# A change to a kernel

A Trainium2 kernel in raw Bass. Each change is traced through the code before it is run; then its result is given, and at the end why.

## The inputs

The reference program's inputs, by name, type and shape:

~~~text
x: float32 [2, 64, 256]
ctx_1024: float32 [2, 1024, 256]
mask_BxS2_bf1: bool [2, 1024]
L0_xattn_ln_x_g: float32 [256]
L0_xattn_ln_x_b: float32 [256]
L0_xattn_ln_l_g: float32 [256]
L0_xattn_ln_l_b: float32 [256]
L0_xattn_qn_g: float32 [64]
L0_xattn_kn_g: float32 [64]
L0_xattn_Wq: float32 [256, 1024]
L0_xattn_Wkv: float32 [256, 2048]
L0_xattn_Wout: float32 [1024, 256]
L0_xattn_bout: float32 [256]
L0_attn_ln_scale: float32 [256]
L0_attn_ln_bias: float32 [256]
L0_attn_qkv_kernel: float32 [256, 3, 1024]
L0_attn_out_kernel: float32 [1024, 256]
L0_ffn_proj: float32 [256, 16]
L0_ffn_C1: float32 [16, 128]
L0_ffn_Win1: float32 [257, 128]
L0_ffn_Wout1: float32 [1024, 128]
L0_ffn_C2: float32 [16, 128]
L0_ffn_Win2: float32 [1025, 128]
L0_ffn_Wout2: float32 [256, 128]
~~~

## The kernel

This version passes the check below. Parts that the changes do not touch are left out, as marked.

~~~python
from contextlib import ExitStack
import concourse.bass as bass
from concourse import mybir
F32 = mybir.dt.float32
F32R = mybir.dt.float32r
BF16 = mybir.dt.bfloat16
ACT = mybir.ActivationFunctionType
ALU = mybir.AluOpType
AX = mybir.AxisListType
P = 128
BIG = 3.0e38
def perceiver_layer(nc, x, ctx, mask, ln_x_g, ln_x_b, ln_l_g, ln_l_b, qn_g, kn_g, Wq, Wkv, Wout, bout,
                    ln_scale, ln_bias, qkv_kernel, out_kernel, proj, C1, Win1, Wout1, C2, Win2, Wout2, out):
    B, M, D = x.shape
    J = ctx.shape[1]
    INNER = Wq.shape[1]
    DH = qn_g.shape[0]
    H = INNER // DH
    DC = D // P
    G = H // 2
    NT = J // P
    KW = J + M
    NB = NT + 1
    TILES = B * NT + 1
    UNITS = B * G
    FA = B * NT // 2
    QI = 2
    ITEMS_A = FA + 2
    ITEMS = TILES + 1
    R = C1.shape[1]
    E = proj.shape[1]
    O = Wout1.shape[0]
    OC = O // P
# ... lines 34 to 42 left out
    with ExitStack() as stack:
        def sb(name, shape, dt=F32):
            return stack.enter_context(nc.sbuf_tensor(name, shape, dt))
        def sem(name):
            return stack.enter_context(nc.semaphore(name))
        knT = sb("knT", [P, B, G, KW])
        xnh = sb("xnh", [P, B * NT, D], F32R)
# ... lines 50 to 60 left out
        raw = sb("raw", [P, 4, D])
        xn = sb("xn", [P, 2, D])
        xg = sb("xg", [P, D])
        xth = sb("xth", [P, 2, DC, P], F32R)
        xtl = sb("xtl", [P, 2, DC, P], F32R)
        sk = sb("sk", [P, 2, INNER])
        qbd = sb("qbd", [P, UNITS, P])
        mbias = sb("mbias", [P, B, KW], BF16)
        rows = sb("rows", [P, 3, D])
        oT = sb("oT", [P, G, P])
        xb = sb("xb", [P, D])
# ... lines 72 to 78 left out
        def early(g, at, width):
            return knT[:, 1, g, at:at + width]
# ... lines 81 to 87 left out
        wq_sb = knT[:, 1, 5:5 + DC, 0:INNER]
        mask8 = early(7, 0, B * J // 4).bitcast(mybir.dt.uint8).rearrange("p (b j) -> p b j", b=B)
        def item(n):
            return n if n < QI else n + 1
        def tile(i):
            return i if i < QI else i - 1
        st = small[:, 0:12].rearrange("p (s n) -> p s n", s=2)
        mv = small[:, 12:20].rearrange("p (s n) -> p s n", s=4)
# ... lines 96 to 108 left out
        lrs = small[:, 201:202]
        mcol = small[:, 202:203]
        b0keys = knT[:, 0, :, :].rearrange("p g n -> p (g n)")
        b1keys = knT[:, 1, :, :].rearrange("p g n -> p (g n)")
# ... lines 113 to 117 left out
        wout1T = raw[:, :, :].rearrange("p a n -> p (a n)")
        win1_sb = xn[:, 0, :].rearrange("p (c r) -> p c r", c=DC)
        wout2_sb = xn[:, 1, :].rearrange("p (c r) -> p c r", c=DC)
        wout2T = xg[:, :]
        cw = b0keys[:, 8192:8192 + 2 * R]
        proj_sb = b0keys[:, 8192 + 2 * R:8192 + 2 * R + DC * E].rearrange("p (c e) -> p c e", c=DC)
# ... lines 124 to 133 left out
        banks = stack.enter_context(nc.psum_tensor("banks", [P, 8, 512], F32))
# ... lines 135 to 147 left out
        consts = sem("consts")
        zeroed = sem("zeroed")
        lat_mv = sem("lat_mv")
        lat_rs = sem("lat_rs")
        lat_hat = sem("lat_hat")
        ln_ready = sem("ln_ready")
        lns_ready = sem("lns_ready")
        dchain = sem("dchain")
        pchain = sem("pchain")
        achain = sem("achain")
        wk_hi = sem("wk_hi")
        wk_lo = sem("wk_lo")
        wv_hi = sem("wv_hi")
        wv_lo = sem("wv_lo")
        mask_ready = sem("mask_ready")
        mv_ready = sem("mv_ready")
        rstd_ready = sem("rstd_ready")
        xhat_ready = sem("xhat_ready")
        xn_ready = sem("xn_ready")
        xnl_ready = sem("xnl_ready")
        xt_ps = sem("xt_ps")
        xth_ready = sem("xth_ready")
        xtl_ready = sem("xtl_ready")
        lnT_ready = sem("lnT_ready")
        k_ps = sem("k_ps")
        sq_ready = sem("sq_ready")
        n2_ready = sem("n2_ready")
        sd_ready = sem("sd_ready")
        rnp_ready = sem("rnp_ready")
        kn_ready = sem("kn_ready")
        kt_ps = sem("kt_ps")
        kt_ready = sem("kt_ready")
        qg_ready = sem("qg_ready")
        s_ps = sem("s_ps")
        max_ready = sem("max_ready")
# ... lines 183 to 193 left out
        o_ready = sem("o_ready")
        w_tail = {k: sem("w_" + k) for k in ("qkv", "outk", "wout", "rows2", "ffn_a", "ffn_b", "c", "bias")}
        xb_ready = sem("xb_ready")
        t_mv = sem("t_mv")
# ... lines 198 to 259 left out
        def k_banks(i):
            return 0 if i >= ITEMS_A or i % 2 == 0 else 3
        def t1_bank(n):
            return 1 if n > FA + 1 else (5 if n % 2 == 0 else 7)
        def t2_bank(i, h):
            return 2 if h == 0 else (6 if i < ITEMS_A else 0)
        block = stack.enter_context(nc.Block())
        logits_ps = banks[:, 3:6, :].rearrange("p a n -> p (a n)")[:, 0:KW]
        def row(v):
            return v.rearrange("(a d) -> a d", a=1).to_broadcast([P, D])
        def block_of(u, j):
            return sp2[:, u % 2, j * P:j * P + (P if j < NT else M)], (P if j < NT else M)
        T3 = [(0, 4), (4, 8), (8, NB)]
        @block.sync
        def _(sp):
            sp.dma_start(xb[:, :], x_rows).then_inc(w_x, 16)
            sp.dma_start(gl, row(ln_l_g)).then_inc(w_lrows, 16)
            sp.dma_start(bl, row(ln_l_b)).then_inc(w_lrows, 16)
            for k in range(B * NT):
                if k >= 4:
                    sp.wait_ge(xn_ready, k - 3)
                sp.dma_start(raw[:, k % 4, :], ctx_tiles[k]).then_inc(w_ctx[k % 4], 16)
                if k == 0:
                    sp.dma_start(rows[:, 0, :], row(ln_x_g)).then_inc(w_rows, 16)
                    sp.dma_start(rows[:, 1, :], row(ln_x_b)).then_inc(w_rows, 16)
                if k == 1:
                    sp.dma_start(wq_sb, wq_v).then_inc(w_q, 16)
                if k == 3:
                    sp.dma_start(rows[:, 2, :], row(bout)).then_inc(w_bout, 16)
                    for b in range(B):
                        sp.dma_start(mask8[:, b, :], mask[b:b + 1, :].to_broadcast([P, J])).then_inc(w_mask, 16)
                    with nc.allow_non_contiguous_dma(reason="four gain columns"):
                        for i, g in enumerate((qn_g, kn_g)):
# ... lines 293 to 312 left out
            sp.wait_ge(xt_ps, TILES)
            sp.wait_ge(xnl_ready, B * NT)
            sp.dma_start(win1_sb, Win1[0:D, :].rearrange("(c p) r -> p c r", p=P)).then_inc(w_tail["ffn_b"], 16)
            sp.dma_start(wout2_sb, Wout2.rearrange("(c p) r -> p c r", p=P)).then_inc(w_tail["ffn_a"], 16)
            with nc.allow_non_contiguous_dma(reason="two bias columns"):
                sp.dma_start(bcols[:, 0:1], Win1[D:D + 1, :].rearrange("a r -> r a")).then_inc(w_tail["bias"], 16)
                sp.dma_start(bcols[:, 1:2], Win2[O:O + 1, :].rearrange("a r -> r a")).then_inc(w_tail["bias"], 16)
            sp.dma_start(rows[:, 0, :], row(ln_scale)).then_inc(w_tail["rows2"], 16)
            sp.dma_start(rows[:, 1, :], row(ln_bias)).then_inc(w_tail["rows2"], 16)
            sp.wait_ge(out_ready, 1)
            sp.dma_start(out_rows, tail["fo"]).then_inc(stored, 16)
            sp.wait_ge(stored, 16)
        @block.gpsimd
        def _(pool):
            own = [0]
            def link(ins):
                own[0] += 1
                ins.then_inc(pchain, 1)
                pool.wait_ge(pchain, own[0])
            def rsqrt_var(mean_var, var_eps, dst, eps, scale=1.0):
                link(nc.gpsimd.tensor_scalar(var_eps, mean_var[:, 1:2], scale, eps, ALU.mult, ALU.add))
                return nc.gpsimd.tensor_tensor(dst, var_eps, mhalf[:, 0:1], ALU.pow)
            def tile_rstd(k):
                pool.wait_ge(mv_ready, k + 1)
                rsqrt_var(mv[:, k % 4, :], ve[:, k % 4:k % 4 + 1], rstd[:, k % 4:k % 4 + 1], 1e-5).then_inc(rstd_ready, 1)
            def tile_norm(k):
                pool.wait_ge(xhat_ready, k + 1)
                if k == 0:
                    pool.wait_ge(w_rows, 32)
                link(nc.gpsimd.tensor_tensor(xg[:, :], raw[:, k % 4, :], rows[:, 0, :], ALU.mult))
                if k >= 2:
                    pool.wait_ge(xt_ps, k)
                nc.gpsimd.tensor_tensor(xn[:, k % 2, :], xg[:, :], rows[:, 1, :], ALU.add).then_inc(xn_ready, 1)
                link(nc.gpsimd.tensor_tensor(xnh[:, k, :], xg[:, :], rows[:, 1, :], ALU.add))
                pool.wait_ge(xn_ready, k + 1)
                nc.gpsimd.tensor_tensor(xnl[:, k, :], xn[:, k % 2, :], xnh[:, k, :].bitcast(F32),
                                        ALU.subtract).then_inc(xnl_ready, 1)
            link(nc.gpsimd.memset(mhalf, -0.5))
            link(nc.gpsimd.memset(ident[:, :], 0.0))
            nc.gpsimd.affine_select(out=ident[:, :], in_=ident[:, :], compare_op=ALU.not_equal, fill=1.0, base=0,
                                    pattern=[[-1, P]], channel_multiplier=1).then_inc(consts, 1)
            nc.gpsimd.memset(mcol, -BIG)
            pool.wait_ge(lat_mv, 1)
            rsqrt_var(lmv, lve, lrs, 1e-10, 1.0 + 1e-5).then_inc(lat_rs, 1)
            tile_rstd(0)
            nc.gpsimd.memset(mbias[:, :, J:KW], 0.0)
            tile_norm(0)
            tile_rstd(1)
            for i in range(ITEMS):
                if i >= ITEMS_A:
                    pool.wait_ge(n2_ready, i + 1)
                    nc.gpsimd.tensor_tensor(rn[:, i % 2, :], n2[:, i % 2, :], mhalf, ALU.pow).then_inc(rnp_ready, 1)
                if i + 1 < B * NT:
                    tile_norm(i + 1)
                if i + 2 < B * NT:
                    tile_rstd(i + 2)
                if i == 1:
                    nc.gpsimd.memset(qbd[:, :, :], 0.0).then_inc(zeroed, 1)
                    pool.wait_ge(w_gain, 64)
                    link(nc.gpsimd.tensor_tensor(qg[:, 2:3], qg[:, 0:1], qg[:, 1:2], ALU.mult))
                    nc.gpsimd.tensor_scalar(qg[:, 3:4], qg[:, 2:3], DH ** -0.5, 0.0, ALU.mult, ALU.add).then_inc(qg_ready, 1)
                if i == 5:
                    pool.wait_ge(w_lat, 16 * B)
                    link(nc.gpsimd.tensor_copy(lnh[:, :, :], lat64))
                    nc.gpsimd.tensor_tensor(lnl[:, :, :], lat64, lnh[:, :, :].bitcast(F32),
                                            ALU.subtract).then_inc(lns_ready, 1)
            pool.wait_ge(w_bout, 16)
            nc.gpsimd.tensor_tensor(xb[:, :], xb[:, :], rows[:, 2, :], ALU.add).then_inc(xb_ready, 1)
            pool.wait_ge(s_ps, UNITS)
            nc.gpsimd.tensor_tensor(tail["dm"][:, 0:M], ident[:, 0:M], ident[:, M:P], ALU.subtract)
            nc.gpsimd.tensor_tensor(tail["dm"][:, M:P], ident[:, M:P], ident[:, 0:M], ALU.subtract)
            nc.gpsimd.tensor_tensor(tail["sel"], ident[:, 0:M], ident[:, M:P], ALU.add).then_inc(dsel_ready, 1)
            nc.gpsimd.iota(kk, pattern=[[1, E]], base=1, channel_multiplier=0,
                           allow_small_or_imprecise_dtypes=True).then_inc(ks_ready, 1)
            for s, (eps, scale) in enumerate(((1e-11, 1.0 + 1e-6), (1e-5, 1.0), (1e-5, 1.0))):
                pool.wait_ge(t_mv, s + 1)
                rsqrt_var(t_mvv, t_ve, t_rstd, eps, scale).then_inc(t_rs, 1)
        @block.scalar
        def _(act):
            own = [0]
            def link(ins):
                own[0] += 1
                ins.then_inc(achain, 1)
                act.wait_ge(achain, own[0])
            for h in range(2):
                act.dma_start(wraw[:, :, h * 512:(h + 1) * 512], wkv_v[:, :, h * 512:(h + 1) * 512]).then_inc(w_k[h], 16)
            def xt_high(n):
                act.wait_ge(xt_ps, n + 1)
                if n >= 2:
                    act.wait_ge(k_ps, 2 * item(n - 2) + 2)
                nc.scalar.activation(xth[:, n % 2, :, :], banks[:, t1_bank(n), 0:D].rearrange("p (c r) -> p c r", c=DC),
                                     ACT.Copy).then_inc(xth_ready, 1)
            def squares(i, h):
                act.wait_ge(k_ps, 2 * i + h + 1)
                if i >= 2:
                    act.wait_ge(kt_ps, 2 * (i - 1))
                nc.scalar.activation(sk[:, i % 2, h * 512:(h + 1) * 512], banks[:, k_banks(i) + h, :],
                                     ACT.Square).then_inc(sq_ready, 1)
            def keys_out(i, h):
                act.wait_ge(kt_ps, 2 * i + h + 1)
                bank = banks[:, t2_bank(i, h), :]
                n = tile(i)
                if i == QI:
                    act.wait_ge(qg_ready, 1)
                    act.wait_ge(zeroed, 1)
                    pairs = qbd[:, :, :].rearrange("p (b g) i -> p b g i", b=B)
                    for e in range(2):
                        e0, e1 = e * DH, (e + 1) * DH
                        ins = nc.scalar.activation(
                            pairs[e0:e1, :, 4 * h:4 * h + 4, e * M:(e + 1) * M],
                            bank[e0:e1, :].rearrange("p (g b i) -> p b g i", g=4, b=B), ACT.Copy, scale=qg[e0:e1, 3:4])
                elif n == 0:
                    ins = nc.scalar.activation(knT[:, :, 4 * h:4 * h + 4, J:KW],
                                               bank.rearrange("p (g b i) -> p b g i", g=4, b=B), ACT.Copy)
                else:
                    b, t = divmod(n - 1, NT)
                    if n == FA + 1 and h == 0:
                        act.wait_ge(lns_ready, 1)
                        act.wait_ge(mask_ready, 1)
                    ins = nc.scalar.activation(knT[:, b, 4 * h:4 * h + 4, t * P:(t + 1) * P],
                                               bank.rearrange("p (g j) -> p g j", g=4), ACT.Copy)
                ins.then_inc(kt_ready, 1)
            def exponentials(u):
                act.wait_ge(max_ready, u + 1)
                nc.scalar.activation(sp2[:, u % 2, :], sp2[:, u % 2, :], ACT.Exp, bias=nmax[:, u:u + 1], scale=-1.0,
                                     accum_out=rsum[:, u:u + 1]).then_inc(exp_ready, 1)
            def probs_high(u, c):
                j0, j1 = T3[c]
                act.wait_ge(pt_ps, 3 * u + c + 1)
                act.wait_ge(u_ps, u)
                rows_ = block_of(u, j0)[1]
                nc.scalar.activation(pth[0:rows_, j0:j1, :], banks[0:rows_, 6, 0:(j1 - j0) * P].rearrange(
                    "p (j r) -> p j r", j=j1 - j0), ACT.Copy).then_inc(pth_ready, 1)
            def mix_out(u):
                act.wait_ge(u_ps, u + 1)
                act.wait_ge(rinv_ready, u + 1)
                act.wait_ge(ut_ps, u)
                nc.scalar.activation(un[:, :], banks[:, 7, 0:D], ACT.Copy, scale=rinv[:, u:u + 1]).then_inc(un_ready, 1)
            def mixT_high(u):
                act.wait_ge(ut_ps, u + 1)
                act.wait_ge(o_ps, u)
                nc.scalar.activation(uth[:, :, :], banks[:, 7, D:2 * D].rearrange("p (c r) -> p c r", c=DC),
                                     ACT.Copy).then_inc(uth_ready, 1)
            def heads_out(u):
                b, g = divmod(u, G)
                act.wait_ge(o_ps, u + 1)
                for h in range(2):
                    last = nc.scalar.activation(oT[h * DH:(h + 1) * DH, g, b * M:(b + 1) * M],
                                                banks[h * DH:(h + 1) * DH, 7, h * M:(h + 1) * M], ACT.Copy)
                last.then_inc(o_ready, 1)
            def wk_high(h):
                act.wait_ge(w_k[h], 16)
                cols = slice(h * 512, (h + 1) * 512)
                nc.scalar.activation(wkh[:, :, cols], wraw[:, :, cols], ACT.Copy).then_inc(wk_hi, 1)
            act.wait_ge(ones_ready, 1)
            nc.scalar.activation(warm[:, 1:2], warm[:, 0:1], ACT.Sqrt)
            wk_high(0)
            xt_high(0)
            nc.scalar.activation(lnTf, banks[:, t1_bank(0), 0:D].rearrange("p (c r) -> p c r", c=DC),
                                 ACT.Copy).then_inc(lnT_ready, 1)
            wk_high(1)
            xt_high(1)
            for i in range(ITEMS_A):
                if i >= 2:
                    keys_out(i - 2, 0)
                    keys_out(i - 2, 1)
                squares(i, 0)
                squares(i, 1)
                act.wait_ge(n2_ready, i + 1)
                nc.scalar.activation(sd[:, i % 2, :], n2[:, i % 2, :], ACT.Sqrt).then_inc(sd_ready, 1)
                if i + 2 != QI and i + 2 <= ITEMS_A:
                    xt_high(tile(i + 2))
                if i == 4:
                    act.wait_ge(w_mask, 32)
                    nc.scalar.activation(mbias[:, :, 0:J], mask8, ACT.Identity, bias=mcol, scale=BIG).then_inc(mask_ready, 1)
                if i in (6, 7):
                    act.wait_ge(w_v, 16)
                    cols = slice((i - 6) * 512, (i - 5) * 512)
                    nc.scalar.activation(wvh[:, :, cols], wraw[:, :, cols], ACT.Copy).then_inc(wv_hi, 1)
            nc.scalar.activation(warm[:, 1:2], warm[:, 0:1], ACT.Exp)
            keys_out(ITEMS_A - 2, 0)
            keys_out(ITEMS_A - 2, 1)
            squares(ITEMS_A, 0)
            keys_out(ITEMS_A - 1, 0)
            keys_out(ITEMS_A - 1, 1)
            squares(ITEMS_A, 1)
            exponentials(0)
            for u in range(UNITS):
                n = FA + 1 + u
                if u > 0:
                    mix_out(u - 1)
                probs_high(u, 0)
                if 0 < u and n < TILES:
                    squares(item(n), 0)
                if u > 0:
                    mixT_high(u - 1)
                if 0 < u and n < TILES:
                    squares(item(n), 1)
                probs_high(u, 1)
                if u > 0:
                    heads_out(u - 1)
                probs_high(u, 2)
                if u + 1 < UNITS and u != G - 1:
                    exponentials(u + 1)
                if n + 1 < TILES:
                    xt_high(n + 1)
                if n < TILES:
                    keys_out(item(n), 0)
                    keys_out(item(n), 1)
                if u == G - 1:
                    exponentials(u + 1)
                if u == UNITS - 2:
                    act.wait_ge(w1T_ps, 1)
                    nc.scalar.activation(wout1T, banks[:, 0:2, :].rearrange("p a n -> p (a n)"), ACT.Copy)
                    nc.scalar.activation(wout2T, banks[:, 2, 0:D], ACT.Copy).then_inc(w1T_ready, 1)
            mix_out(UNITS - 1)
            mixT_high(UNITS - 1)
# ... lines 530 to 532 left out
            hps = banks[:, 1, 0:D].rearrange("p (c r) -> p c r", c=DC)
            nc.scalar.activation(hT, hps, ACT.Copy)
            for e in range(2):
                last = nc.scalar.activation(hq[:, :, e * M:(e + 1) * M], hps[:, :, M:P], ACT.Copy)
            last.then_inc(hT_ready, 1)
            act.wait_ge(q2_ps, 1)
            nc.scalar.activation(tail["q2"], banks[:, 4:6, :].rearrange("p a n -> p (a n)"), ACT.Copy).then_inc(q2_ready, 1)
            for i, src in enumerate((dmin, dneg)):
                act.wait_ge(dl_ready, i + 1)
                nc.scalar.activation(src, src, ACT.Exp, scale=DH ** -0.5).then_inc(e_ready, 1)
            act.wait_ge(v2_ps, 1)
            nc.scalar.activation(tail["v2"][0:M, :], banks[0:M, 6:8, :].rearrange("p a n -> p (a n)"), ACT.Copy).then_inc(v2_ready, 1)
            act.wait_ge(cT_ps, 1)
            nc.scalar.activation(tail["cT"], banks[:, 2:4, :].rearrange("p a n -> p (a n)"), ACT.Copy).then_inc(cT_ready, 1)
            act.wait_ge(fT_ps, 1)
            nc.scalar.activation(tail["hT"], banks[:, 1, 0:D], ACT.Copy).then_inc(fT_ready, 1)
            act.wait_ge(z1_ps, 1)
            act.wait_ge(w_tail["bias"], 32)
            nc.scalar.activation(tail["z1"], banks[:, 3, 0:P], ACT.Identity, bias=bcols[:, 0:1]).then_inc(z1_ready, 1)
            act.wait_ge(delta_ready, 1)
            nc.scalar.activation(cs2, cs2, ACT.Sqrt).then_inc(root_ready, 1)
            act.wait_ge(aT_ps, 1)
            nc.scalar.activation(tail["aT"][0:E, :], banks[0:E, 4, 0:P], ACT.Copy).then_inc(aT_ready, 1)
            act.wait_ge(g_ps, 2)
            nc.scalar.activation(tail["zg"], banks[:, 6, 0:P], ACT.Copy).then_inc(g_ready, 1)
            for h in range(2):
                act.wait_ge(h1_ps, h + 1)
                nc.scalar.activation(tail["hg"][:, h * 512:(h + 1) * 512], banks[:, h, :], ACT.Gelu).then_inc(h1_ready, 1)
        @block.vector
        def _(dve):
            own = [0]
            def link(ins):
                own[0] += 1
                ins.then_inc(dchain, 1)
                dve.wait_ge(dchain, own[0])
            def stats(src, dst, tmp6):
                link(nc.vector.bn_stats(tmp6, src))
                return nc.vector.bn_aggr(dst, tmp6)
            def center(dst, src, mean, rs):
                return nc.vector.tensor_scalar(dst, src, mean, rs, ALU.subtract, ALU.mult)
            def tile_stats(k):
                dve.wait_ge(w_ctx[k % 4], 16 * (k // 4 + 1))
                if k >= 4:
                    dve.wait_ge(xhat_ready, k - 3)
                stats(raw[:, k % 4, :], mv[:, k % 4, :], st[:, k % 2, :]).then_inc(mv_ready, 1)
            def tile_center(k):
                dve.wait_ge(rstd_ready, k + 1)
                center(raw[:, k % 4, :], raw[:, k % 4, :], mv[:, k % 4, 0:1], rstd[:, k % 4:k % 4 + 1]).then_inc(xhat_ready, 1)
            def xt_low(n):
                dve.wait_ge(xth_ready, n + 1)
                if n == 0:
                    dve.wait_ge(lnT_ready, 1)
                nc.vector.tensor_tensor(xtl[:, n % 2, :, :], banks[:, t1_bank(n), 0:D].rearrange("p (c r) -> p c r", c=DC),
                                        xth[:, n % 2, :, :].bitcast(F32), ALU.subtract).then_inc(xtl_ready, 1)
            def key_norm2(i, h):
                dve.wait_ge(sq_ready, 2 * i + h + 1)
                link(nc.vector.tensor_reduce(n2[:, i % 2, 8 * h:8 * h + 8],
                                             sk[:, i % 2, h * 512:(h + 1) * 512].rearrange("p (h d) -> p h d", d=DH),
                                             AX.X, ALU.add))
            def key_clamp(i):
                nc.vector.tensor_scalar(n2[:, i % 2, :], n2[:, i % 2, :], 1.0 / DH, 1e-16, ALU.mult, ALU.max).then_inc(n2_ready, 1)
            def key_scale(i, h):
                if i >= ITEMS_A:
                    dve.wait_ge(rnp_ready, i - ITEMS_A + 1)
                nc.vector.tensor_tensor(
                    sk[:, i % 2, h * 512:(h + 1) * 512].rearrange("p (h d) -> p h d", d=DH),
                    banks[:, k_banks(i) + h, :].rearrange("p (h d) -> p h d", d=DH),
                    rn[:, i % 2, 8 * h:8 * h + 8].to_broadcast([P, 8, DH]), ALU.mult).then_inc(kn_ready, 1)
            def logits_max(u):
                dve.wait_ge(s_ps, u + 1)
                if u == 0:
                    dve.wait_ge(mask_ready, 1)
                if u >= 2:
                    dve.wait_ge(pt_ps, 3 * (u - 1))
                nc.vector.tensor_tensor_reduce(out=sp2[:, u % 2, :], in0=logits_ps, in1=mbias[:, u // G, :], scale=-1.0,
                                               scalar=BIG, op0=ALU.add, op1=ALU.min,
                                               accum_out=nmax[:, u:u + 1]).then_inc(max_ready, 1)
            def inverse_sum(u):
                dve.wait_ge(exp_ready, u + 1)
                nc.vector.reciprocal(rinv[:, u:u + 1], rsum[:, u:u + 1]).then_inc(rinv_ready, 1)
            def probs_low(u, c):
                j0, j1 = T3[c]
                rows_ = block_of(u, j0)[1]
                dve.wait_ge(pth_ready, 3 * u + c + 1)
                nc.vector.tensor_tensor(ptl[0:rows_, j0:j1, :], banks[0:rows_, 6, 0:(j1 - j0) * P].rearrange(
                    "p (j r) -> p j r", j=j1 - j0), pth[0:rows_, j0:j1, :].bitcast(F32), ALU.subtract).then_inc(ptl_ready, 1)
            def mixT_low(u):
                dve.wait_ge(uth_ready, u + 1)
                nc.vector.tensor_tensor(utl[:, :, :], banks[:, 7, D:2 * D].rearrange("p (c r) -> p c r", c=DC),
                                        uth[:, :, :].bitcast(F32), ALU.subtract).then_inc(utl_ready, 1)
# ... lines 623 to 630 left out
            dve.wait_ge(lat_rs, 1)
            nc.vector.scalar_tensor_tensor(lnf, latg, lrs, bl, ALU.mult, ALU.add).then_inc(ln_ready, 1)
            tile_center(0)
            tile_stats(1)
            def wk_low(h):
                dve.wait_ge(wk_hi, h + 1)
                cols = slice(h * 512, (h + 1) * 512)
                nc.vector.tensor_tensor(wkl[:, :, cols], wraw[:, :, cols], wkh[:, :, cols].bitcast(F32),
                                        ALU.subtract).then_inc(wk_lo, 1)
            def wv_low(h):
                dve.wait_ge(wv_hi, h + 1)
                cols = slice(h * 512, (h + 1) * 512)
                nc.vector.tensor_tensor(wvl[:, :, cols], wraw[:, :, cols], wvh[:, :, cols].bitcast(F32),
                                        ALU.subtract).then_inc(wv_lo, 1)
# ... lines 645 to 647 left out
            xt_low(1)
            for i in range(ITEMS_A):
                key_norm2(i, 0)
                key_norm2(i, 1)
# ... lines 652 to 656 left out
                key_scale(i, 1)
                if i + 2 != QI and i + 2 <= ITEMS_A:
                    xt_low(tile(i + 2))
                tile_stats(i + 2)
            key_norm2(ITEMS_A, 0)
            key_norm2(ITEMS_A, 1)
            key_clamp(ITEMS_A)
            logits_max(0)
            wv_low(0)
            wv_low(1)
            inverse_sum(0)
            for u in range(UNITS):
                n = FA + 1 + u
                keys = n < TILES
                probs_low(u, 0)
                if keys and u > 0:
                    key_norm2(item(n), 0)
                if u > 0:
                    mixT_low(u - 1)
                if keys and u > 0:
                    key_norm2(item(n), 1)
                    key_clamp(item(n))
                probs_low(u, 1)
                if keys and n + 2 < B * NT:
                    tile_center(n + 2)
                if u + 1 < UNITS and u != G - 1 and not keys:
                    logits_max(u + 1)
                probs_low(u, 2)
                if u + 1 < UNITS and u != G - 1 and keys:
                    logits_max(u + 1)
                if keys and n + 3 < B * NT:
                    tile_stats(n + 3)
                if keys:
                    key_scale(item(n), 0)
                    key_scale(item(n), 1)
                if n + 1 < TILES:
                    xt_low(n + 1)
# ... lines 694 to 698 left out
            def norm(s, src, dst):
                stats(src, t_mvv, t_st).then_inc(t_mv, 1)
                dve.wait_ge(t_rs, s + 1)
                return center(dst, src, t_mvv[:, 0:1], t_rstd)
            dve.wait_ge(y_ps, 1)
            dve.wait_ge(xb_ready, 1)
            nc.vector.tensor_tensor(tail["x1"], banks[:, 0, 0:D], xb[:, :], ALU.add).then_inc(x1_ready, 1)
            dve.wait_ge(x1_ready, 1)
            stats(tail["x1"], t_mvv, t_st).then_inc(t_mv, 1)
            dve.wait_ge(t_mv, 1)
            dve.wait_ge(w_tail["rows2"], 32)
            link(nc.vector.scalar_tensor_tensor(tail["t1"], tail["x1"], t_mvv[:, 0:1], rows[:, 0, :], ALU.subtract, ALU.mult))
            dve.wait_ge(t_rs, 1)
            nc.vector.scalar_tensor_tensor(tail["t0"], tail["t1"], t_rstd, rows[:, 1, :], ALU.mult, ALU.add).then_inc(h_ready, 1)
            dve.wait_ge(q2_ready, 1)
            dve.wait_ge(k2_ps, 1)
            link(nc.vector.tensor_tensor(tail["pr"], banks[:, 2:4, :].rearrange("p a n -> p (a n)"), tail["q2"], ALU.mult))
            nc.vector.tensor_reduce(logit, tail["pr"].rearrange("p (h d) -> p h d", d=DH), AX.X, ALU.add).then_inc(l_ready, 1)
            dve.wait_ge(dl_ps, 1)
            nc.vector.tensor_scalar(dmin, banks[:, 1, D:D + H], 0.0, None, ALU.min).then_inc(dl_ready, 1)
            nc.vector.tensor_scalar(dneg, banks[:, 1, D:D + H], -1.0, 0.0, ALU.mult, ALU.min).then_inc(dl_ready, 1)
            dve.wait_ge(e_ready, 2)
            link(nc.vector.tensor_tensor(tmp, dmin, dneg, ALU.add))
            link(nc.vector.reciprocal(dneg, tmp))
            link(nc.vector.tensor_tensor(dmin, dmin, dneg, ALU.mult))
# ... lines 724 to 727 left out
            dve.wait_ge(y2_ps, 1)
            nc.vector.tensor_tensor(tail["x2"], banks[:, 0, 0:D], tail["x1"], ALU.add).then_inc(x2_ready, 1)
            dve.wait_ge(x2_ready, 1)
            norm(1, tail["x2"], tail["t0"]).then_inc(f_ready, 1)
            dve.wait_ge(e_ps, 1)
            link(norm(2, banks[:, 2, 0:E], zraw))
            link(nc.vector.max(zsort[:, 0:8], zraw))
            link(nc.vector.match_replace(zrest, zsort[:, 0:8], zraw, -BIG))
            link(nc.vector.max(zsort[:, 8:16], zrest))
            link(nc.vector.tensor_scalar(zz, zraw, zsort[:, 0:1], 0.5, ALU.subtract, ALU.mult))
# ... lines 738 to 740 left out
            link(nc.vector.memset(zraw, 1.0))
            link(nc.vector.tensor_tensor_scan(cs, zraw, zs, 0.0, ALU.mult, ALU.add))
            link(nc.vector.tensor_tensor_scan(cs2, zraw, tmp, 0.0, ALU.mult, ALU.add))
            dve.wait_ge(ks_ready, 1)
            link(nc.vector.reciprocal(zsort, kk))
# ... lines 746 to 749 left out
            link(nc.vector.tensor_tensor(cs2, cs2, kk, ALU.mult))
            link(nc.vector.tensor_scalar(cs2, cs2, -1.0, 1.0, ALU.mult, ALU.add))
            link(nc.vector.tensor_tensor(cs2, cs2, zsort, ALU.mult))
            nc.vector.tensor_scalar(cs2, cs2, 0.0, None, ALU.max).then_inc(delta_ready, 1)
            dve.wait_ge(root_ready, 1)
            link(nc.vector.tensor_tensor(cs, cs, cs2, ALU.subtract))
            link(nc.vector.tensor_tensor(tmp, cs, zs, ALU.is_le))
            link(nc.vector.tensor_reduce(supp, tmp, AX.X, ALU.add))
            link(nc.vector.scalar_tensor_tensor(tmp, kk, supp, cs, ALU.is_equal, ALU.mult))
            link(nc.vector.tensor_reduce(taus, tmp, AX.X, ALU.add))
            link(nc.vector.tensor_scalar(zz, zz, taus, 0.0, ALU.subtract, ALU.max))
            nc.vector.tensor_tensor(zz, zz, zz, ALU.mult).then_inc(a_ready, 1)
# ... lines 762 to 765 left out
            dve.wait_ge(g_ready, 1)
            nc.vector.scalar_tensor_tensor(tail["zg"], banks[:, 3, 0:P], bcols[:, 1:2], tail["zg"], ALU.add,
                                           ALU.mult).then_inc(zg2_ready, 1)
            dve.wait_ge(f_ps, 1)
            nc.vector.tensor_tensor(tail["fo"], banks[:, 2, 0:D], tail["x2"], ALU.add).then_inc(out_ready, 1)
        @block.tensor
        def _(pe):
            def transposes(dst, src, count, width=P, rows_=P):
                for i in range(count):
                    last = nc.tensor.transpose(dst[0:width, i * P:i * P + rows_], src(i), ident[0:rows_, 0:rows_])
                return last
            def norm_transposed(n):
                if n == 0:
                    pe.wait_ge(consts, 1)
                    pe.wait_ge(ln_ready, 1)
                    src = lnf
                else:
                    pe.wait_ge(xn_ready, n)
                    src = xn[:, (n - 1) % 2, :]
                if n > FA + 1:
                    pe.wait_ge(kn_ready, 2 * item(n - 1) + 2)
                elif n >= 2:
                    pe.wait_ge(xtl_ready, n - 1)
                    pe.wait_ge(lnT_ready, 1)
                transposes(banks[:, t1_bank(n), :], lambda c: src[:, c * P:(c + 1) * P], DC).then_inc(xt_ps, 1)
            def project(i, h):
                if i >= ITEMS_A + 1:
                    pe.wait_ge(kt_ready, 2 * i)
                elif i >= 2:
                    pe.wait_ge(kn_ready, 2 * (i - 1))
                dst = banks[:, k_banks(i) + h, :]
                cols = slice(h * 512, (h + 1) * 512)
                if i == QI:
                    pe.wait_ge(lnT_ready, 1)
                    pe.wait_ge(w_q, 16)
                    for c in range(DC):
                        last = nc.tensor.matmul(dst, lnTf[:, c, :], wq_sb[:, c, cols], start=(c == 0), stop=(c == DC - 1))
                    last.then_inc(k_ps, 1)
                    return
                n = tile(i)
                pe.wait_ge(xth_ready, n + 1)
                if i == 0:
                    pe.wait_ge(wk_hi, h + 1)
                for k, (a, w) in enumerate(((xth, wkh), (xth, wkl), (xtl, wkh))):
                    if k == 1 and i == 0:
                        pe.wait_ge(wk_lo, h + 1)
                    if k == 2:
                        pe.wait_ge(xtl_ready, n + 1)
                    for c in range(DC):
                        last = nc.tensor.matmul(dst, a[:, n % 2, c, :], w[:, c, cols], start=(k == 0 and c == 0),
                                                stop=(k == 2 and c == DC - 1))
                last.then_inc(k_ps, 1)
            def keys_transposed(i, h):
                pe.wait_ge(kn_ready, 2 * i + h + 1)
                if i > 0 and (h == 0 or i < ITEMS_A):
                    pe.wait_ge(kt_ready, 2 * i - 1 + h)
                transposes(banks[:, t2_bank(i, h), :],
                           lambda j: sk[:, i % 2, (4 * h + j) * P:(4 * h + j + 1) * P], 4).then_inc(kt_ps, 1)
            def logits(u, part):
                b, g = divmod(u, G)
                if part == 0:
                    pe.wait_ge(kt_ready, 2 * ITEMS_A if b == 0 else 2 * ITEMS)
                    pe.wait_ge(max_ready, u)
                c0, c1 = ((0, 512), (512, 1024), (1024, KW))[part]
                ins = nc.tensor.matmul(banks[:, 3 + part, 0:c1 - c0], qbd[:, u, :], knT[:, b, g, c0:c1], start=True, stop=True)
                if part == 2:
                    ins.then_inc(s_ps, 1)
            def probs_transposed(u, c):
                j0, j1 = T3[c]
                if c == 0:
                    pe.wait_ge(exp_ready, u + 1)
                pe.wait_ge(ptl_ready, 3 * u + c)
                transposes(banks[:, 6, :], lambda i: block_of(u, j0 + i)[0], j1 - j0,
                           width=block_of(u, j0)[1]).then_inc(pt_ps, 1)
            def mix(u):
                b = u // G
                if u % G == 0:
                    pe.wait_ge(xnl_ready, NT * (b + 1))
                    pe.wait_ge(lns_ready, 1)
                pe.wait_ge(o_ready, u)
                for c, (j0, j1) in enumerate(T3):
                    pe.wait_ge(ptl_ready, 3 * u + c + 1)
                    for j in range(j0, j1):
                        r = block_of(u, j)[1]
                        xh = xnh[:, b * NT + j, :] if j < NT else lnh[:, b, :]
                        xl = xnl[:, b * NT + j, :] if j < NT else lnl[:, b, :]
                        for i, (p_, x_) in enumerate(((pth, xh), (pth, xl), (ptl, xh))):
                            last = nc.tensor.matmul(banks[:, 7, 0:D], p_[0:r, j, :], x_, start=(j == 0 and i == 0),
                                                    stop=(j == NB - 1 and i == 2))
                last.then_inc(u_ps, 1)
            def mix_transposed(u):
                pe.wait_ge(un_ready, u + 1)
                transposes(banks[:, 7, D:2 * D], lambda c: un[:, c * P:(c + 1) * P], DC).then_inc(ut_ps, 1)
            def values(u):
                g = u % G
                pe.wait_ge(utl_ready, u + 1)
                if u == 0:
                    pe.wait_ge(wv_lo, 2)
                steps = [(w, a, c) for c in range(DC) for w, a in ((wvh, uth), (wvl, uth), (wvh, utl))]
                for i, (w, a, c) in enumerate(steps):
                    last = nc.tensor.matmul(banks[:, 7, 0:P], w[:, c, g * P:(g + 1) * P], a[:, c, :], start=(i == 0),
                                            stop=(i == len(steps) - 1))
                last.then_inc(o_ps, 1)
            norm_transposed(0)
            for i in range(ITEMS_A + 1):
                if i + 1 != QI and i < ITEMS_A:
                    norm_transposed(tile(i + 1))
                if i >= 2:
                    keys_transposed(i - 2, 0)
                    keys_transposed(i - 2, 1)
                project(i, 0)
                project(i, 1)
            keys_transposed(ITEMS_A - 1, 0)
            keys_transposed(ITEMS_A - 1, 1)
            for part in range(3):
                logits(0, part)
            for u in range(UNITS):
                n = FA + 1 + u
                has_keys = n < TILES
                ahead = u + 1 < UNITS and u != G - 1
                probs_transposed(u, 0)
                if has_keys and u > 0:
                    project(item(n), 0)
                if not has_keys and ahead:
                    logits(u + 1, 0)
                if u > 0:
                    mix_transposed(u - 1)
                if has_keys and u > 0:
                    project(item(n), 1)
                probs_transposed(u, 1)
                if not has_keys and ahead:
                    logits(u + 1, 1)
                if u > 0:
                    values(u - 1)
                if has_keys and ahead:
                    logits(u + 1, 0)
                    logits(u + 1, 1)
                if ahead and not has_keys:
                    logits(u + 1, 2)
                probs_transposed(u, 2)
                if ahead and has_keys:
                    logits(u + 1, 2)
                mix(u)
                if n + 1 < TILES:
                    norm_transposed(n + 1)
                if has_keys:
                    keys_transposed(item(n), 0)
                    keys_transposed(item(n), 1)
                if u == G - 1:
                    for part in range(3):
                        logits(u + 1, part)
                if u == UNITS - 3:
                    pe.wait_ge(w_tail["ffn_a"], 32)
                    pe.wait_ge(kt_ready, 2 * ITEMS)
                    transposes(banks[:, 0, :], lambda i: wout1_sb[:, i, :], 4)
                    transposes(banks[:, 1, :], lambda i: wout1_sb[:, 4 + i, :], 4)
# ... lines 922 to 988 left out
_NAMES = ["x", "ctx_1024", "mask_BxS2_bf1", "L0_xattn_ln_x_g", "L0_xattn_ln_x_b", "L0_xattn_ln_l_g", "L0_xattn_ln_l_b",
# ... lines 990 to 992 left out
def kernel(**inputs):
# ... lines 994 to 998 left out
    for name in _NAMES:
# ... lines 1000 to 1003 left out
        args.append(nc.dram_tensor(f"in_{name}", a.shape, mybir.dt.from_np(a.dtype), kind="ExternalInput").ap())
    shape = np.shape(inputs["x"])
    args.append(nc.dram_tensor("out_0", shape, F32, kind="ExternalOutput").ap())
# ... lines 1007 to 1010 left out
~~~

## The check

Each version is built for the chip and then run in the instruction-level simulator with its race detector on. The run must end, and the outputs must be finite and agree with the reference within bounds. A version can fail by a data race, a semaphore race, a deadlock, NaN or inf, wrong values, a read of memory that it has not written, or a refusal by the build. The simulator fills memory that was never written with NaN and refuses most reads of bytes that still belong to an earlier tile.

## Change 1, to the kernel above

~~~diff
--- before.py
+++ after.py
@@ -164,6 +164,7 @@
         rstd_ready = sem("rstd_ready")
         xhat_ready = sem("xhat_ready")
         xn_ready = sem("xn_ready")
+        xnh_ready = sem("xnh_ready")
         xnl_ready = sem("xnl_ready")
         xt_ps = sem("xt_ps")
         xth_ready = sem("xth_ready")
@@ -343,8 +344,7 @@
                 if k >= 2:
                     pool.wait_ge(xt_ps, k)
                 nc.gpsimd.tensor_tensor(xn[:, k % 2, :], xg[:, :], rows[:, 1, :], ALU.add).then_inc(xn_ready, 1)
-                link(nc.gpsimd.tensor_tensor(xnh[:, k, :], xg[:, :], rows[:, 1, :], ALU.add))
-                pool.wait_ge(xn_ready, k + 1)
+                pool.wait_ge(xnh_ready, k + 1)
                 nc.gpsimd.tensor_tensor(xnl[:, k, :], xn[:, k % 2, :], xnh[:, k, :].bitcast(F32),
                                         ALU.subtract).then_inc(xnl_ready, 1)
             link(nc.gpsimd.memset(mhalf, -0.5))
@@ -352,6 +352,7 @@
             nc.gpsimd.affine_select(out=ident[:, :], in_=ident[:, :], compare_op=ALU.not_equal, fill=1.0, base=0,
                                     pattern=[[-1, P]], channel_multiplier=1).then_inc(consts, 1)
             nc.gpsimd.memset(mcol, -BIG)
+            nc.gpsimd.memset(qbd[:, :, :], 0.0).then_inc(zeroed, 1)
             pool.wait_ge(lat_mv, 1)
             rsqrt_var(lmv, lve, lrs, 1e-10, 1.0 + 1e-5).then_inc(lat_rs, 1)
             tile_rstd(0)
@@ -366,12 +367,11 @@
                     tile_norm(i + 1)
                 if i + 2 < B * NT:
                     tile_rstd(i + 2)
-                if i == 1:
-                    nc.gpsimd.memset(qbd[:, :, :], 0.0).then_inc(zeroed, 1)
+                if i == 0:
                     pool.wait_ge(w_gain, 64)
                     link(nc.gpsimd.tensor_tensor(qg[:, 2:3], qg[:, 0:1], qg[:, 1:2], ALU.mult))
                     nc.gpsimd.tensor_scalar(qg[:, 3:4], qg[:, 2:3], DH ** -0.5, 0.0, ALU.mult, ALU.add).then_inc(qg_ready, 1)
-                if i == 5:
+                if i == FA:
                     pool.wait_ge(w_lat, 16 * B)
                     link(nc.gpsimd.tensor_copy(lnh[:, :, :], lat64))
                     nc.gpsimd.tensor_tensor(lnl[:, :, :], lat64, lnh[:, :, :].bitcast(F32),
@@ -402,6 +402,9 @@
                     act.wait_ge(k_ps, 2 * item(n - 2) + 2)
                 nc.scalar.activation(xth[:, n % 2, :, :], banks[:, t1_bank(n), 0:D].rearrange("p (c r) -> p c r", c=DC),
                                      ACT.Copy).then_inc(xth_ready, 1)
+            def context_high(k):
+                act.wait_ge(xn_ready, k + 1)
+                nc.scalar.activation(xnh[:, k, :], xn[:, k % 2, :], ACT.Copy).then_inc(xnh_ready, 1)
             def squares(i, h):
                 act.wait_ge(k_ps, 2 * i + h + 1)
                 if i >= 2:
@@ -428,7 +431,7 @@
                     b, t = divmod(n - 1, NT)
                     if n == FA + 1 and h == 0:
                         act.wait_ge(lns_ready, 1)
-                        act.wait_ge(mask_ready, 1)
+                        act.wait_ge(mask_ready, 2)
                     ins = nc.scalar.activation(knT[:, b, 4 * h:4 * h + 4, t * P:(t + 1) * P],
                                                bank.rearrange("p (g j) -> p g j", g=4), ACT.Copy)
                 ins.then_inc(kt_ready, 1)
@@ -471,20 +474,23 @@
             nc.scalar.activation(lnTf, banks[:, t1_bank(0), 0:D].rearrange("p (c r) -> p c r", c=DC),
                                  ACT.Copy).then_inc(lnT_ready, 1)
             wk_high(1)
+            context_high(0)
             xt_high(1)
             for i in range(ITEMS_A):
                 if i >= 2:
                     keys_out(i - 2, 0)
                     keys_out(i - 2, 1)
                 squares(i, 0)
+                context_high(i + 1)
                 squares(i, 1)
                 act.wait_ge(n2_ready, i + 1)
                 nc.scalar.activation(sd[:, i % 2, :], n2[:, i % 2, :], ACT.Sqrt).then_inc(sd_ready, 1)
                 if i + 2 != QI and i + 2 <= ITEMS_A:
                     xt_high(tile(i + 2))
-                if i == 4:
+                if i in (4, 5):
                     act.wait_ge(w_mask, 32)
-                    nc.scalar.activation(mbias[:, :, 0:J], mask8, ACT.Identity, bias=mcol, scale=BIG).then_inc(mask_ready, 1)
+                    nc.scalar.activation(mbias[:, i - 4, 0:J], mask8[:, i - 4, :], ACT.Identity, bias=mcol,
+                                         scale=BIG).then_inc(mask_ready, 1)
                 if i in (6, 7):
                     act.wait_ge(w_v, 16)
                     cols = slice((i - 6) * 512, (i - 5) * 512)
@@ -493,6 +499,7 @@
             keys_out(ITEMS_A - 2, 0)
             keys_out(ITEMS_A - 2, 1)
             squares(ITEMS_A, 0)
+            context_high(ITEMS_A + 1)
             keys_out(ITEMS_A - 1, 0)
             keys_out(ITEMS_A - 1, 1)
             squares(ITEMS_A, 1)
@@ -509,6 +516,8 @@
                 if 0 < u and n < TILES:
                     squares(item(n), 1)
                 probs_high(u, 1)
+                if 0 < u and item(n) + 1 < B * NT:
+                    context_high(item(n) + 1)
                 if u > 0:
                     heads_out(u - 1)
                 probs_high(u, 2)
@@ -601,7 +610,7 @@
             def logits_max(u):
                 dve.wait_ge(s_ps, u + 1)
                 if u == 0:
-                    dve.wait_ge(mask_ready, 1)
+                    dve.wait_ge(mask_ready, 2)
                 if u >= 2:
                     dve.wait_ge(pt_ps, 3 * (u - 1))
                 nc.vector.tensor_tensor_reduce(out=sp2[:, u % 2, :], in0=logits_ps, in1=mbias[:, u // G, :], scale=-1.0,
@@ -823,12 +832,15 @@
                            lambda j: sk[:, i % 2, (4 * h + j) * P:(4 * h + j + 1) * P], 4).then_inc(kt_ps, 1)
             def logits(u, part):
                 b, g = divmod(u, G)
-                if part == 0:
+                if u == 0:
+                    pe.wait_ge(kt_ready, 2 * ITEMS_A - (1 if part == 1 else 2))
+                    pe.wait_ge(kn_ready, 2 * ITEMS_A)
+                elif part == 0:
                     pe.wait_ge(kt_ready, 2 * ITEMS_A if b == 0 else 2 * ITEMS)
                     pe.wait_ge(max_ready, u)
                 c0, c1 = ((0, 512), (512, 1024), (1024, KW))[part]
                 ins = nc.tensor.matmul(banks[:, 3 + part, 0:c1 - c0], qbd[:, u, :], knT[:, b, g, c0:c1], start=True, stop=True)
-                if part == 2:
+                if part == (1 if u == 0 else 2):
                     ins.then_inc(s_ps, 1)
             def probs_transposed(u, c):
                 j0, j1 = T3[c]
@@ -876,9 +888,10 @@
                 project(i, 0)
                 project(i, 1)
             keys_transposed(ITEMS_A - 1, 0)
+            logits(0, 0)
+            logits(0, 2)
             keys_transposed(ITEMS_A - 1, 1)
-            for part in range(3):
-                logits(0, part)
+            logits(0, 1)
             for u in range(UNITS):
                 n = FA + 1 + u
                 has_keys = n < TILES
~~~

### Trace

1. Hunks in order.
 - New semaphore `xnh_ready`.
 - Pool `tile_norm`: the linked write of `xnh[:, k, :]` and the `xn_ready` self-wait go; a wait `xnh_ready >= k+1` comes in before the `xnl` subtract.
 - Pool: the `qbd` memset (`zeroed`) moves before the loop; the `qg` work moves from i=1 to i=0; the `lnh`/`lnl` work moves from i=5 to i=FA.
 - ACT: new `context_high(k)` reads `xn[:, k % 2, :]` and writes `xnh[:, k, :]`.
 - ACT: `keys_out` waits `mask_ready` 2.
 - ACT: calls `context_high(0)`, `context_high(i+1)` between the two `squares(i, h)`, `context_high(ITEMS_A + 1)` before `squares(ITEMS_A, 1)`, and one guarded call in the unit loop. The mask conversion is split over i=4 and i=5.
 - DVE `logits_max` waits `mask_ready` 2.
 - PE: `logits(0, part)` gets new waits, order 0, 2, 1, and `s_ps` on part 1.

2. Sizes. `w_mask` 32 gives B=2. The ranges `512`, `1024`, `KW` and `T3` fit J=1024, M=64, so NT=8, NB=9 and TILES=17. `h * 512` over two halves gives INNER=1024, and DC=4 fits D=512. Then G=8, UNITS=16, FA=8, ITEMS_A=10, ITEMS=18. Item 10 is tile 9.

3. Is every `xnh` slot written exactly once and in order? ACT runs k=0, then 1..10 in the loop (i=0..9), then 11. In the unit loop n=9+u, item(n)=10+u, and the call is k=11+u while k<16, for u=1..4: k=12..15. That is 16 increments, in rising order, matching Pool's waits 1..16. The count closes.

4. Data hazards of the new copy. `context_high(k)` waits `xn_ready >= k+1`, set by the add that writes `xn[:, k % 2, :]`. Pool next writes that slot in `tile_norm(k+2)`, after having waited `xnh_ready >= k+1` in `tile_norm(k)`, so the ACT read is complete. The removed link also covered `xg` and the completion of `xn`; the new wait implies `xn_ready`, since ACT waited for it. `mix` waits `xnl_ready`, which follows `xnh_ready`. The copy from SBUF fp32 to an F32R tile on ACT is the same kind of write as `wkh`. No race here.

5. Where can ACT stop at `context_high`? For k, the chain is: `act.wait_ge(xn_ready, k + 1)`; Pool's `tile_norm(k)` first does `pool.wait_ge(xhat_ready, k + 1)`; the printed increment of `xhat_ready` is the one in `tile_center(k)` on DVE. So the place of `tile_center(k)` in DVE order matters against `sq_ready` waits.

6. First trips. DVE trip i starts with `key_norm2(i, 0)` and `key_norm2(i, 1)`; the latter waits `sq_ready >= 2i+2`, which only `squares(i, 1)` supplies. Lines 652 to 656 are left out, and lines 645 to 647 too. `tile_center(1)` could stand in either, so i=0 is not settled by print. For i=1, `context_high(2)` needs `tile_center(2)`. That needs `rstd_ready` 3, then `mv_ready` 3, then `tile_stats(2)`, which is the last line of DVE trip 0 (`tile_stats(i + 2)`). The next DVE lines are `key_norm2(1, 0)` and `key_norm2(1, 1)`. So `tile_center(2)` can stand only after `key_norm2(1, 1)`, which needs `sq_ready` 4. ACT issues `squares(1, 1)` only after `context_high(2)`. This is a closed cycle.

7. Does that depend on the omitted lines? A check on fully printed ones: after the ACT loop come `squares(ITEMS_A, 0)`, `context_high(11)`, `keys_out(9, 0)`, `keys_out(9, 1)`, `squares(10, 1)`. `context_high(11)` waits `xn_ready` 12, so Pool needs `xhat_ready` 12. On DVE, `tile_stats(11)` is the end of trip i=9; then follow `key_norm2(10, 0)`, `key_norm2(10, 1)`, `key_clamp`, `logits_max(0)`, and only at u=0 `tile_center(n + 2)` = `tile_center(11)`. `key_norm2(10, 1)` waits `sq_ready >= 22`, whose 22nd increment is `squares(10, 1)`, behind `context_high(11)` on ACT. Again a cycle, with every link printed.

8. Can anything break the cycle? ACT's stream waits on its sequencer in program order, and the Trainium skill calls ACT and DVE queues strict FIFO, so `squares(i, 1)` cannot pass the waiting copy. Counts cannot come from elsewhere: `xn_ready` rises once per `tile_norm`, and centre 11 cannot be issued before stats 11. The passing code had no such link, because ACT never waited on `xn_ready` and could issue `squares(i, 1)` at once.

9. Unit loop placement. `context_high(11+u)` follows `probs_high(u, 1)`, and DVE's `tile_center(11+u)` follows `probs_low(u, 1)`, which needs that same `probs_high`. The order agrees there, so those calls do not add a cycle.

10. Moved Pool work. `zeroed` and `qg_ready` come earlier than their wait in `keys_out(QI, h)`. The `w_gain` loads are in sync trip k=3, which has no slot wait ahead of it. The `lns_ready` work at i=8 precedes the first waits on it, in `keys_out(10, 0)` and `mix(0)`; whether an omitted sync line waits on it is not visible.

11. Mask. i=4 converts b=0 and i=5 converts b=1; `mask_ready` reaches 2 before `keys_out(10, 0)` overwrites the early region and before `logits_max(0)`. The slices keep [128, 1024] shapes on both sides. This closes.

12. Early logits. Part 0 (tiles 1..4) and part 2 (latents) need `kt_ready` 18, items 0..8, for g=0 in half 0. Part 1 needs tile 8, item 9 half 0: `kt_ready` 19. Banks 3 and 4 hold item 9's keys, guarded by `kn_ready` 20. Bank 5 held tile 8's transpose, guarded by `project(9, h)` waiting `xtl_ready` 9. `s_ps` on part 1, issued last, covers all three since matmuls complete in program order. This closes.

13. Weighing. The data accesses are ordered and the other hunks close. The certain fault is the position of `context_high` ahead of `squares(i, 1)`: ACT waits for Pool, Pool for DVE, DVE for ACT. It is forced by i=1 at the latest and repeated at item 10, on every schedule. No output is reached, so the forecast is a deadlock.

Verdict before the run: it deadlocks (chance of passing: 3 in 100).

### Result

The version deadlocked.

~~~text
DeadlockException: Deadlock detected!
simulate(): machine quiescent with 29 timeline(s) still parked — deadlock:
  core 0 I-1064: parked on SemWait { wait: SyncWait { sync_type: semaphore, id: 143, ant_name: Some("sq_ready"), wait_mode: sem_ge_imm, wait_value: Some(2), wait_reg: None }, receive_overhead_ns: 7 }
  core 0 I-152: parked on SemWait { wait: SyncWait { sync_type: semaphore, id: 134, ant_name: Some("xhat_ready"), wait_mode: sem_ge_imm, wait_value: Some(2), wait_reg: None }, receive_overhead_ns: 35 }
[cut]
~~~

## Trying a fix

Steps 6 and 7 found it: `sq_ready` 2 is `key_norm2(0, 1)`, `xhat_ready` 2 is `tile_norm(1)`; the message is cut. Step 9 errs: `tile_norm(11 + u)` waits `xt_ps` 11+u, behind `mix(u)`, hence `probs_high(u, 2)`. Each copy must follow its producers' ACT inputs.

~~~diff
--- before.py
+++ after.py
@@ -482,8 +482,8 @@
                     keys_out(i - 2, 1)
                 squares(i, 0)
-                context_high(i + 1)
                 squares(i, 1)
                 act.wait_ge(n2_ready, i + 1)
                 nc.scalar.activation(sd[:, i % 2, :], n2[:, i % 2, :], ACT.Sqrt).then_inc(sd_ready, 1)
+                context_high(i + 1)
                 if i + 2 != QI and i + 2 <= ITEMS_A:
                     xt_high(tile(i + 2))
@@ -500,5 +500,4 @@
             keys_out(ITEMS_A - 2, 1)
             squares(ITEMS_A, 0)
-            context_high(ITEMS_A + 1)
             keys_out(ITEMS_A - 1, 0)
             keys_out(ITEMS_A - 1, 1)
@@ -517,6 +516,4 @@
                     squares(item(n), 1)
                 probs_high(u, 1)
-                if 0 < u and item(n) + 1 < B * NT:
-                    context_high(item(n) + 1)
                 if u > 0:
                     heads_out(u - 1)
@@ -526,4 +523,6 @@
                 if n + 1 < TILES:
                     xt_high(n + 1)
+                if item(n) + 1 < B * NT:
+                    context_high(item(n) + 1)
                 if n < TILES:
                     keys_out(item(n), 0)
~~~

After the `sd` copy, both squares and `sd_ready` are out, so DVE can likely reach `tile_center(i + 1)` in the left-out lines. In units 0 to 4 the copy follows `xt_high(n + 1)`, whose `xt_ps` count is the one `tile_norm(11 + u)` needs. Calls still number 16, as 1 + 10 + 5, in rising order. The remaining risk is a left-out wait or alias touched by the moved Pool work, or a race the deadlock hid. Chance of passing: 83 in 100.

The patched version passed the check.

The run confirms that the new places, taken together, end the deadlock and yield correct outputs; the patched version was not run on a chip. It cures the fault. The `sd` "copy" is an `ACT.Sqrt`. That each trip of DVE reaches `tile_center(i + 1)` in left-out lines was a guess, marked "likely". Given up is the copy's place between the two `squares`. By the printed order, the unit call could also stand after `keys_out(item(n), 1)`; that place was not run. The unit-loop move was not tested alone.

## Why change 1 failed

The deciding rule comes from the code: each engine's stream reaches its waits in program order, so a wait must not need work that stands behind it on the same engine, even through other engines.

Before the change no printed line of ACT waited on `xn_ready`. Pool made `xnh` itself, so `squares(i, 1)` could be issued without the next tile's norm.

A chip would hang too, since the semaphore waits are unsatisfiable; not run there.

The trace in hindsight. Step 7 decided it with printed links only; step 6 closed the cycle at i=1 whatever the left-out lines hold and left i=0 open, and the message puts the stop at i=0. The result settles the doubt over `tile_center(1)`: it stands behind `key_norm2(0, 1)`.

Step 9 is false: "those calls do not add a cycle". It compared the places of `probs_high` and `tile_center` but left out Pool's reuse wait on the `xn` slot. At u=1 that wait ends only with `norm_transposed(11)`, late in the same unit on PE. This second cycle was masked by the first and never run; the patched version has removed both. Step 13's "the other hunks close" falls with step 9, since the unit-loop call is a hunk of its own.

Step 2's "DC=4 fits D=512" is false too. `mix_transposed` writes `banks[:, 7, D:2 * D]` inside a bank of 512 columns, and `wout1T`, which has 4 * D columns, takes two banks, or 1024 columns. So D is 256 and DC is 2; the verdict does not use either number.

To carry over. When new work on one engine waits for another engine's product, follow every wait that the producer must pass, the buffer-reuse waits included, through all engines, and check that none depends on work the waiting engine issues later in its stream.
